# Re-staging of the projection phase across all five engines: finer interleaving, later pipeline stages and a double-buffered transposed input

A Trainium2 kernel in raw Bass, reviewed for correctness before it was run.

## The reference

~~~python
import numpy as np
import jax
import jax.numpy as jnp
def _softmax(x, axis=-1):
    return jax.nn.softmax(x, axis=axis)
def _gelu(x):
    return jax.nn.gelu(x, approximate=True)
def _silu(x):
    return jax.nn.silu(x)
def _sigmoid(x):
    return jax.nn.sigmoid(x)
def _layernorm(x, axis=-1, eps=1e-05):
    m = jnp.mean(x, axis=axis, keepdims=True)
    v = jnp.var(x, axis=axis, keepdims=True)
    return (x - m) / jnp.sqrt(v + eps)
def _scatter_add(tgt, idx, src, axis=0):
    return tgt.at[idx].add(src)
def _segment_sum(src, seg, n):
    return jax.ops.segment_sum(src, seg, n)
kernel_name = 'mk_macaron_d1_jaxref_r4_6227c6'
def setup_inputs(seed: int=0):
    np.random.seed(seed)
    _w = jnp.asarray
    def _L0_attn_setup():
        import jax, jax.numpy as jnp
        import numpy as np
        LAMBDA_0 = 1.0
        EPS = 1e-06
        key = jax.random.key(seed)
        ks = jax.random.split(key, 5)
        B, T, D, H = (4, 512, 256, 128)
        x = jax.random.normal(ks[0], (B, T, D), dtype=jnp.float32)
        Wq = jax.random.normal(ks[1], (H, D), dtype=jnp.float32) * D ** (-0.5)
        Wk = jax.random.normal(ks[2], (H, D), dtype=jnp.float32) * D ** (-0.5)
        Wv = jax.random.normal(ks[3], (H, D), dtype=jnp.float32) * D ** (-0.5)
        Wo = jax.random.normal(ks[4], (D, H), dtype=jnp.float32) * H ** (-0.5)
        bq = jnp.zeros((H,), jnp.float32)
        bk = jnp.zeros((H,), jnp.float32)
        bv = jnp.zeros((H,), jnp.float32)
        bo = jnp.zeros((D,), jnp.float32)
        return {'x': x, 'Wq': Wq, 'bq': bq, 'Wk': Wk, 'bk': bk, 'Wv': Wv, 'bv': bv, 'Wo': Wo, 'bo': bo}
    _L0_attn_in = _L0_attn_setup()
    def _L0_ffn_setup():
        import jax, jax.numpy as jnp
        import numpy as np
        EMB = 256
        FF = 4 * EMB
        def _ternary(w):
            scale = jnp.maximum(jnp.mean(jnp.abs(w)), 1e-08)
            w_t = jnp.clip(jnp.round(w / scale), -1.0, 1.0)
            return w + jax.lax.stop_gradient(w_t - w)
        key = jax.random.key(seed)
        kx, k1, k2, kb1, kb2 = jax.random.split(key, 5)
        x = jax.random.normal(kx, (4, 512, EMB), dtype=jnp.float32)
        lim1 = 1.0 / np.sqrt(EMB)
        lim2 = 1.0 / np.sqrt(FF)
        W1 = jax.random.uniform(k1, (FF, EMB), jnp.float32, -lim1, lim1)
        b1 = jax.random.uniform(kb1, (FF,), jnp.float32, -lim1, lim1)
        W2 = jax.random.uniform(k2, (EMB, FF), jnp.float32, -lim2, lim2)
        b2 = jax.random.uniform(kb2, (EMB,), jnp.float32, -lim2, lim2)
        return {'x': x, 'W1': W1, 'b1': b1, 'W2': W2, 'b2': b2}
    _L0_ffn_in = _L0_ffn_setup()
    _d = {'L0_attn_x': _L0_attn_in['x'], 'L0_attn_Wq': _L0_attn_in['Wq'], 'L0_attn_bq': _L0_attn_in['bq'], 'L0_attn_Wk': _L0_attn_in['Wk'], 'L0_attn_bk': _L0_attn_in['bk'], 'L0_attn_Wv': _L0_attn_in['Wv'], 'L0_attn_bv': _L0_attn_in['bv'], 'L0_attn_Wo': _L0_attn_in['Wo'], 'L0_attn_bo': _L0_attn_in['bo'], 'L0_ffn_W1': _L0_ffn_in['W1'], 'L0_ffn_b1': _L0_ffn_in['b1'], 'L0_ffn_W2': _L0_ffn_in['W2'], 'L0_ffn_b2': _L0_ffn_in['b2']}
    _x0 = _d['L0_attn_x']
    _d['L0_attn_x'] = jax.random.normal(jax.random.fold_in(jax.random.key(seed), 1), (8, 1024, 256), dtype=_x0.dtype)
    del _x0
    return _d
def reference(L0_attn_x, L0_attn_Wq, L0_attn_bq, L0_attn_Wk, L0_attn_bk, L0_attn_Wv, L0_attn_bv, L0_attn_Wo, L0_attn_bo, L0_ffn_W1, L0_ffn_b1, L0_ffn_W2, L0_ffn_b2):
    def _L0_attn_ref(x, Wq, bq, Wk, bk, Wv, bv, Wo, bo):
        import jax, jax.numpy as jnp
        import numpy as np
        LAMBDA_0 = 1.0
        EPS = 1e-06
        B, T, D = x.shape
        H = Wq.shape[0]
        Q = jnp.einsum('btd,hd->bth', x, Wq) + bq
        K = jnp.einsum('btd,hd->bth', x, Wk) + bk
        V = jnp.einsum('btd,hd->bth', x, Wv) + bv
        A0 = jnp.broadcast_to(jnp.eye(H, dtype=jnp.float32) / LAMBDA_0, (B, H, H))
        M0 = jnp.zeros((B, H, H), jnp.float32)
        def step(carry, qkv):
            A, M = carry
            q, k, v = qkv
            s_t = jnp.sum(k * q, axis=-1, keepdims=True)
            u = k / (jnp.linalg.norm(k, axis=-1, keepdims=True) + EPS)
            Au = jnp.einsum('bij,bj->bi', A, u)
            denom = 1.0 + jnp.sum(u * Au, axis=-1, keepdims=True)
            A = A - jnp.einsum('bi,bj->bij', Au, Au) / denom[..., None]
            z = Au / denom
            alpha = s_t * z
            M = M + jnp.einsum('bi,bj->bij', v, alpha)
            o = jnp.einsum('bij,bj->bi', M, q)
            return ((A, M), o)
        qkv = (jnp.swapaxes(Q, 0, 1), jnp.swapaxes(K, 0, 1), jnp.swapaxes(V, 0, 1))
        _, O = jax.lax.scan(step, (A0, M0), qkv)
        O = jnp.swapaxes(O, 0, 1)
        return jnp.einsum('bth,dh->btd', O, Wo) + bo
    def _L0_ffn_ref(x, W1, b1, W2, b2):
        import jax, jax.numpy as jnp
        import numpy as np
        EMB = 256
        FF = 4 * EMB
        def _ternary(w):
            scale = jnp.maximum(jnp.mean(jnp.abs(w)), 1e-08)
            w_t = jnp.clip(jnp.round(w / scale), -1.0, 1.0)
            return w + jax.lax.stop_gradient(w_t - w)
        h = jnp.einsum('bsd,fd->bsf', x, _ternary(W1)) + b1
        h = jax.nn.gelu(h, approximate=False)
        out = jnp.einsum('bsf,df->bsd', h, _ternary(W2)) + b2
        return out
    x = L0_attn_x
    x = x + 0.5 * _L0_ffn_ref(_layernorm(x, axis=-1), L0_ffn_W1, L0_ffn_b1, L0_ffn_W2, L0_ffn_b2)
    x = x + _L0_attn_ref(_layernorm(x, axis=-1), L0_attn_Wq, L0_attn_bq, L0_attn_Wk, L0_attn_bk, L0_attn_Wv, L0_attn_bv, L0_attn_Wo, L0_attn_bo)
    x = x + 0.5 * _L0_ffn_ref(_layernorm(x, axis=-1), L0_ffn_W1, L0_ffn_b1, L0_ffn_W2, L0_ffn_b2)
    return x
_drawn_inputs = setup_inputs
def setup_inputs(seed=0):
    import zlib
    import numpy as np
    out = dict(_drawn_inputs(seed))
    spreads = {'L0_attn_bq': (0.0, 0.1),
     'L0_attn_bk': (0.0, 0.1),
     'L0_attn_bv': (0.0, 0.1),
     'L0_attn_bo': (0.0, 2.0)}
    factors = {'L0_ffn_b1': 8.0, 'L0_ffn_b2': 200.0}
    for name, (base, spread) in spreads.items():
        noise = np.random.default_rng([zlib.crc32(name.encode()), seed]).standard_normal(out[name].shape)
        drawn = base * np.exp(spread * noise) if base else spread * noise
        out[name] = jnp.asarray(drawn.astype(out[name].dtype))
    for name, factor in factors.items():
        out[name] = (out[name] * factor).astype(out[name].dtype)
    return out
~~~

## The kernel before

This version passed the check below.

Parts that the change does not touch are left out, as marked.

~~~python
from contextlib import ExitStack
import concourse.bass as bass
from concourse import mybir
F32 = mybir.dt.float32
F16 = mybir.dt.float16
ALU = mybir.AluOpType
ACT = mybir.ActivationFunctionType
AX_X = mybir.AxisListType.X
P = 128
BATCH, T, D = 8, 1024, 256
H = 128
FF = 1024
DC = D // P
FC = FF // P
TOKENS = BATCH * T
BLOCK = 512
BT = BLOCK // P
NBLOCK = TOKENS // BLOCK
CHUNKS = T // P
NP = BATCH * CHUNKS
GROUP = 4
NG = NP // GROUP
LN_EPS = 1e-5
NORM_EPS = 1e-6
W = 32
RW = W // 2
NW = P // W
def wait(eng, sem, value):
    if not isinstance(value, int) or value > 0:
        eng.wait_ge(sem, value)
class Step:
    def __init__(self, pair, parity):
        self.pair, self.s, self.n = pair, parity, pair * 2 + parity
    def later(self, k):
        p = self.s + k
        return Step(self.pair + p // 2, p % 2)
def steps(eng, count, body, head=3, tail=1):
    for n in range(head):
        body(Step(n // 2, n % 2))
# ... lines 40 to 48 left out
def prepare(nc, ctx, a, c):
    def sb(name, shape, dt=F32):
        return ctx.enter_context(nc.sbuf_tensor(name, shape, dt))
# ... lines 52 to 61 left out
    with ExitStack() as own:
        def tmp(name, shape, dt=F32):
            return own.enter_context(nc.sbuf_tensor(name, shape, dt))
        def sem(name):
            return own.enter_context(nc.semaphore(name))
# ... lines 67 to 76 left out
        ps = own.enter_context(nc.psum_tensor("mean_psum", [P, 2], F32))
# ... lines 78 to 85 left out
        with nc.Block() as block:
# ... lines 87 to 118 left out
            def _(v):
# ... lines 120 to 124 left out
                for i in range(2):
                    v.wait_ge(abs_done, i + 1)
                    link(nc.vector.tensor_reduce(part[:, i], absw[:, i].rearrange("p (a b) -> p a b", b=64),
                                                 AX_X, ALU.add))
                    nc.vector.tensor_reduce(colsum[:, i:i + 1], part[:, i], AX_X, ALU.add).then_inc(sums_done, 1)
                v.wait_ge(mean_done, 1)
                link(nc.vector.tensor_scalar(thr[:, 0], ps[:], 1e-8, 0.5, ALU.max, ALU.mult))
# ... lines 132 to 142 left out
def feed_forward(nc, name, src, dst, c):
    x_v = src.rearrange("(n p t) d -> n p t d", p=P, t=BT)
    o_v = dst.rearrange("(n p t) d -> n p t d", p=P, t=BT)
    with ExitStack() as ctx:
        def sb(what, shape, dt=F32):
            return ctx.enter_context(nc.sbuf_tensor(f"{name}_{what}", shape, dt))
        def psum(what, shape, dt=F32):
            return ctx.enter_context(nc.psum_tensor(f"{name}_{what}", shape, dt))
        def sem(what):
            return ctx.enter_context(nc.semaphore(f"{name}_{what}"))
# ... lines 153 to 187 left out
        def two_ahead(st):
            return not isinstance(st.n, int) or st.n + 2 < NBLOCK
        def run(eng, step):
            steps(eng, NBLOCK, step, tail=3)
        with nc.Block() as block:
# ... lines 193 to 206 left out
            def _(v):
                def stats(st):
                    v.wait_ge(x_in[st.s], 16 * (st.pair + 1))
                    for t in range(BT):
                        i = nc.vector.bn_stats(bn[:, t], x[st.s][:, t])
# ... lines 212 to 237 left out
                def finish(st, t):
                    v.wait_ge(y_done, BT * st.n + t + 1)
                    if t == 0:
                        v.wait_ge(xb_done, st.n + 1)
                        wait(v, stored[st.s], st.pair * 16)
                    nc.vector.scalar_tensor_tensor(out=xo[st.s][:, t], in0=ps_y[t % 2][:], scalar=0.5,
                                                   in1=xb[st.s][:, t], op0=ALU.mult, op1=ALU.add
# ... lines 245 to 267 left out
            def _(pool):
                def rsqrt(st):
                    pool.wait_ge(stats_done, st.n + 1)
                    nc.gpsimd.tensor_tensor(ve[:], mv[:, :, 1], c.eps[:], ALU.add).then_inc(ve_done, 1)
                    pool.wait_ge(ve_done, st.n + 1)
                    wait(pool, xn_done, st.n)
                    nc.gpsimd.tensor_tensor(rstd[:], ve[:], c.minus_half[:], ALU.pow).then_inc(rstd_done, 1)
                def split(st):
                    pool.wait_ge(xh_done, st.n + 1)
                    wait(pool, tr_done, st.n)
                    nc.gpsimd.tensor_tensor(xl[:], xn[:], xh[:], ALU.subtract).then_inc(xl_done, 1)
                def add_bias(st):
                    pool.wait_ge(x_in[st.s], 16 * (st.pair + 1))
                    wait(pool, xo_done, BT * (st.n - 1)) if not is_first(st) else None
                    nc.gpsimd.tensor_tensor(xb[st.s][:], x[st.s][:],
                                            c.hb2[:].unsqueeze(1).to_broadcast([P, BT, D]),
                                            ALU.add).then_inc(xb_done, 1)
                def step(st):
                    if not is_last(st, NBLOCK):
# ... lines 287 to 295 left out
            def _(act):
# ... lines 297 to 300 left out
                def gelu(st, f):
# ... lines 302 to 305 left out
                    nc.scalar.activation(ps_h[f % 4][:], ps_h[f % 4][:], ACT.Gelu,
                                         bias=c.b1[:, f:f + 1]).then_inc(g_done, 1)
                def store(st):
                    wait(act, xo_done, BT * (st.n + 1))
                    act.dma_start(o_v[st.n], xo[st.s][:]).then_inc(stored[st.s], 16)
                def step(st):
                    late = st.later(-2)
                    for f in range(FC):
                        gelu(st, f)
                        if f == 2 and not (isinstance(st.n, int) and st.n < 2):
                            store(late)
                        if f == 0 and not is_last(st, NBLOCK):
                            high(st.later(1))
                high(Step(0, 0))
# ... lines 320 to 325 left out
            def _(pe):
                def turn(st):
# ... lines 328 to 330 left out
                    for i, part in enumerate((xh, xl)):
                        for d in range(DC):
                            for t in range(BT):
                                ins = nc.tensor.transpose(ps_t[i][:, d, t * P:(t + 1) * P],
                                                          part[:, t, d * P:(d + 1) * P], c.ident16[:])
                    ins.then_inc(tr_done, 1)
                def first_product(st, f):
                    if f == 0:
                        pe.wait_ge(xT_done, 2 * (st.n + 1))
                    if not (is_first(st) and f < 4):
                        pe.wait_ge(hl_done, FC * st.n + f - 3)
                    k = 0
                    for d in range(DC):
                        for part in (xTh, xTl):
                            ins = nc.tensor.matmul(ps_h[f % 4][:], c.w1[:, d, f * P:(f + 1) * P], part[st.s][:, d],
                                                   start=(k == 0), stop=(k == 2 * DC - 1))
                            k += 1
                    ins.then_inc(h_done, 1)
                def second_product(st, t, half):
                    if t == 0 and half == 0:
                        pe.wait_ge(hl_done, FC * (st.n + 1))
                    if half == 0 and not (is_first(st) and t < 2):
                        pe.wait_ge(xo_done, BT * st.n + t - 1)
                    for f in range(half * FC // 2, (half + 1) * FC // 2):
                        for part in (hh, hl):
                            ins = nc.tensor.matmul(ps_y[t % 2][:], part[st.s][:, f, t * P:(t + 1) * P], c.w2[:, f],
                                                   start=(f == 0 and part is hh), stop=(f == FC - 1 and part is hl))
                    if half:
                        ins.then_inc(y_done, 1)
                def step(st):
                    first, last, prev = is_first(st), is_last(st, NBLOCK), st.later(-1)
                    for f in range(FC):
                        first_product(st, f)
                        if not first and f > 0:
                            second_product(prev, (f - 1) // 2, (f - 1) % 2)
                        if f == 5 and not last:
                            turn(st.later(1))
                    if not first:
# ... lines 369 to 371 left out
                for t in range(BT):
                    for half in range(2):
                        second_product(Step((NBLOCK - 1) // 2, (NBLOCK - 1) % 2), t, half)
def project(nc, x1, m, c, a):
    HC = CHUNKS // 2
    NSTEP = 2 * BATCH
    x_v = x1.rearrange("(n c t) d -> n t c d", c=HC, t=P)
    qT_v, uT_v, vs_v = (y.rearrange("(c b) i j -> b i c j", b=BATCH) for y in (m.qT, m.uT, m.vs))
    with ExitStack() as ctx:
        def sb(what, shape, dt=F32):
            return ctx.enter_context(nc.sbuf_tensor(f"proj_{what}", shape, dt))
        def psum(what, shape, dt=F32):
            return ctx.enter_context(nc.psum_tensor(f"proj_{what}", shape, dt))
        def sem(what):
            return ctx.enter_context(nc.semaphore(f"proj_{what}"))
        w = sb("wqkv", [P, DC, 3 * H])
        bias = sb("bqkv", [P, 3 * H])
        x = [sb(f"x{s}", [P, HC, D]) for s in range(2)]
        bn = sb("bn", [P, HC, 6])
        gate = sb("gate", [P, 1])
        mv = sb("mean_var", [P, HC, 2])
        ve = sb("var_eps", [P, HC])
        rstd = sb("rstd", [P, HC])
        xn = sb("xn", [P, HC, D])
        aT = sb("aT", [P, HC, DC, P])
        qkv = [sb(f"qkv{s}", [P, HC, 3 * H]) for s in range(2)]
        junk = sb("junk", [P, HC, H])
        junk_v = sb("junk_v", [P, HC, H])
        ksq = sb("k_squared", [P, HC])
        kq = sb("k_dot_q", [P, HC])
        norm = sb("k_norm", [P, HC])
        norm_eps = sb("k_norm_eps", [P, HC])
        rnorm = sb("k_norm_inverse", [P, HC])
        u = [sb(f"u{s}", [P, HC, H]) for s in range(2)]
        vs = [sb(f"v_scaled{s}", [P, HC, H]) for s in range(2)]
        qT = [sb(f"qT{s}", [P, HC, P]) for s in range(2)]
        uT = [sb(f"uT{s}", [P, HC, P]) for s in range(2)]
        ps_a = psum("ps_a", [P, HC, DC, P])
        ps_q = [psum(f"ps_q{i}", [P, 512]) for i in range(2)]
        ps_x = [psum(f"ps_x{i}", [P, HC, P]) for i in range(2)]
        ps_p = psum("ps_p", [P, HC, P])
        w_in = sem("w_in")
        x_in = [sem(f"x_in{s}") for s in range(2)]
# ... lines 415 to 421 left out
        ta_done = sem("ta_done")
        aT_done = sem("aT_done")
        q_done = sem("q_done")
        qkv_done = sem("qkv_done")
        ksq_done = sem("ksq_done")
        kq_done = sem("kq_done")
        norm_done = sem("norm_done")
        norm_eps_done = sem("norm_eps_done")
        rnorm_done = sem("rnorm_done")
        u_done = sem("u_done")
        vs_done = sem("vs_done")
        tx_done = sem("tx_done")
        qT_done = sem("qT_done")
        uT_done = sem("uT_done")
        p_done = sem("p_done")
        kk_done = sem("kk_done")
        stored = [sem(f"stored{s}") for s in range(2)]
        def stage(st, lag, what):
            at = st.later(lag)
            if not isinstance(at.n, int) or 0 <= at.n < NSTEP:
                what(at)
        def run(eng, step):
            steps(eng, NSTEP + 2, step, head=5, tail=3)
        with nc.Block() as block:
            @block.sync
            def _(sp):
                def load(st):
                    if not (isinstance(st.n, int) and st.n < 2):
                        wait(sp, xn_done, st.n - 1)
                    sp.dma_start(x[st.s][:], x_v[st.n]).then_inc(x_in[st.s], 16)
                def store(st):
                    lo, hi = HC * st.s, HC * st.s + HC
                    sp.wait_ge(vs_done, st.n + 1)
                    sp.dma_start(vs_v[st.pair, :, lo:hi], vs[st.s][:]).then_inc(stored[st.s], 16)
                    sp.wait_ge(qT_done, st.n + 1)
                    sp.dma_start(qT_v[st.pair, :, lo:hi], qT[st.s][:]).then_inc(stored[st.s], 16)
                    sp.wait_ge(uT_done, st.n + 1)
                    sp.dma_start(uT_v[st.pair, :, lo:hi], uT[st.s][:]).then_inc(stored[st.s], 16)
                def step(st):
                    stage(st, 1, load)
                    stage(st, -2, store)
                sp.dma_start(w[:], a["WqkvT"].rearrange("(c p) n -> p c n", p=P)).then_inc(w_in, 16)
                sp.dma_start(bias[:], a["bqkv"].partition_broadcast(P)).then_inc(w_in, 16)
                load(Step(0, 0))
                run(sp, step)
                for s in range(2):
                    sp.wait_ge(stored[s], 48 * NSTEP // 2)
            @block.vector
            def _(v):
                def stats(st):
                    v.wait_ge(x_in[st.s], 16 * (st.pair + 1))
                    for t in range(HC):
                        i = nc.vector.bn_stats(bn[:, t], x[st.s][:, t])
                    i.then_inc(bn_done, 1)
                    v.wait_ge(bn_done, st.n + 1)
                    wait(v, rstd_done, st.n)
                    nc.vector.memset(gate[:], 0.0)
                    for t in range(HC):
                        i = nc.vector.bn_aggr(mv[:, t], bn[:, t])
                    i.then_inc(stats_done, 1)
                def normalise(st):
                    v.wait_ge(rstd_done, st.n + 1)
                    wait(v, ta_done, st.n)
                    for t in range(HC):
                        i = nc.vector.tensor_scalar(xn[:, t], x[st.s][:, t], mv[:, t, 0:1], rstd[:, t:t + 1],
                                                    ALU.subtract, ALU.mult)
                    i.then_inc(xn_done, 1)
                def add_bias(st, half):
                    if not half and not is_first(st):
                        wait(v, tx_done, st.n - 1)
                        wait(v, vs_done, st.n - 1)
                        wait(v, u_done, st.n - 1)
                    for j in range(2 * half, 2 * half + 2):
                        v.wait_ge(q_done, HC * st.n + j + 1)
                        nc.vector.tensor_tensor(qkv[st.s][:, j], ps_q[j % 2][:, :3 * H], bias[:],
                                                ALU.add).then_inc(qkv_done, 1)
                def k_dot_q(st):
                    v.wait_ge(qkv_done, HC * (st.n + 1))
                    wait(v, vs_done, st.n)
                    for j in range(HC):
                        i = nc.vector.tensor_tensor_reduce(junk_v[:, j], qkv[st.s][:, j, 0:H],
                                                           qkv[st.s][:, j, H:2 * H],
                                                           1.0, 0.0, ALU.mult, ALU.add, kq[:, j:j + 1])
                    i.then_inc(kq_done, 1)
                def invert_norm(st):
                    v.wait_ge(norm_done, st.n + 1)
                    wait(v, u_done, st.n)
                    nc.vector.tensor_scalar(norm_eps[:], norm[:], NORM_EPS, None, ALU.add).then_inc(norm_eps_done, 1)
                    v.wait_ge(norm_eps_done, st.n + 1)
                    nc.vector.reciprocal(rnorm[:], norm_eps[:]).then_inc(rnorm_done, 1)
                def prefix(st):
                    v.wait_ge(p_done, st.n + 1)
                    for j in range(HC):
                        chunk = HC * st.s + j
                        if chunk == CHUNKS - 1:
                            nc.vector.memset(gate[:], 0.0).then_inc(kk_done, 1)
                            break
                        wait(v, kk_done, HC * st.n + j)
                        nc.vector.tensor_tensor(m.KK[:, bass.ds(st.pair + (chunk + 1) * BATCH, 1), :],
                                                ps_p[:, j:j + 1], m.KK[:, bass.ds(st.pair + chunk * BATCH, 1), :],
                                                ALU.add).then_inc(kk_done, 1)
                def step(st):
                    stage(st, 0, stats)
                    stage(st, -1, lambda x: add_bias(x, 0))
                    stage(st, 0, normalise)
                    stage(st, -1, lambda x: add_bias(x, 1))
                    stage(st, -1, k_dot_q)
                    stage(st, -2, prefix)
                    stage(st, -1, invert_norm)
                for b in range(BATCH):
                    i = nc.vector.tensor_copy(m.KK[:, b], c.ident[:])
                i.then_inc(kk_start, 1)
                v.wait_ge(kk_start, 1)
                v.wait_ge(w_in, 32)
                run(v, step)
            @block.gpsimd
            def _(pool):
                def rsqrt(st):
                    pool.wait_ge(stats_done, st.n + 1)
                    nc.gpsimd.tensor_tensor(ve[:], mv[:, :, 1], c.eps[:], ALU.add).then_inc(ve_done, 1)
                    pool.wait_ge(ve_done, st.n + 1)
                    wait(pool, xn_done, st.n)
                    nc.gpsimd.tensor_tensor(rstd[:], ve[:], c.minus_half[:], ALU.pow).then_inc(rstd_done, 1)
                def root(st):
                    pool.wait_ge(ksq_done, st.n + 1)
                    wait(pool, norm_eps_done, st.n)
                    nc.gpsimd.tensor_tensor(norm[:], ksq[:], c.plus_half[:], ALU.pow).then_inc(norm_done, 1)
                def scale_v(st):
                    pool.wait_ge(kq_done, st.n + 1)
                    wait(pool, stored[st.s], 48 * st.pair)
                    nc.gpsimd.tensor_tensor(vs[st.s][:], qkv[st.s][:, :, 2 * H:],
                                            kq[:].unsqueeze(2).to_broadcast([P, HC, H]),
                                            ALU.mult).then_inc(vs_done, 1)
                def step(st):
                    stage(st, 0, rsqrt)
                    stage(st, -1, root)
                    stage(st, -1, scale_v)
                nc.gpsimd.memset(m.Tn[:], 0.0)
                nc.gpsimd.memset(m.Tt[:], 0.0)
                for i in range(2):
                    nc.gpsimd.memset(m.R[i][:], 0.0)
                nc.gpsimd.memset(m.lane_ident[:], 0.0).then_inc(lane_zero, 1)
                pool.wait_ge(lane_zero, 1)
                for h in range(2):
                    half = m.lane_ident[h * NP:(h + 1) * NP]
                    nc.gpsimd.affine_select(out=half, in_=half, compare_op=ALU.not_equal, fill=1.0, base=h,
                                            pattern=[[2, RW], [-1, W]], channel_multiplier=0).then_inc(lane_zero, 1)
                pool.wait_ge(lane_zero, 3)
                run(pool, step)
            @block.scalar
            def _(act):
                def copy_aT(st):
                    act.wait_ge(ta_done, st.n + 1)
                    wait(act, q_done, HC * st.n)
                    for i in range(2):
                        nc.scalar.activation(aT[:, 2 * i:2 * i + 2], ps_a[:, 2 * i:2 * i + 2],
                                             ACT.Copy).then_inc(aT_done, 1)
                def square(st):
                    wait(act, norm_done, st.n)
                    for j in range(HC):
                        act.wait_ge(qkv_done, HC * st.n + j + 1)
                        i = nc.scalar.activation(junk[:, j], qkv[st.s][:, j, H:2 * H], ACT.Square,
                                                 accum_out=ksq[:, j:j + 1])
                    i.then_inc(ksq_done, 1)
                def scale_u(st):
                    act.wait_ge(rnorm_done, st.n + 1)
                    if not is_first(st):
                        wait(act, p_done, st.n - 1)
                    for j in range(HC):
                        i = nc.scalar.activation(u[st.s][:, j], qkv[st.s][:, j, H:2 * H], ACT.Copy,
                                                 scale=rnorm[:, j:j + 1])
                    i.then_inc(u_done, 1)
                def copy_qu(st):
                    act.wait_ge(tx_done, st.n + 1)
                    wait(act, stored[st.s], 48 * st.pair)
                    nc.scalar.activation(qT[st.s][:], ps_x[0][:], ACT.Copy).then_inc(qT_done, 1)
                    nc.scalar.activation(uT[st.s][:], ps_x[1][:], ACT.Copy).then_inc(uT_done, 1)
                def step(st):
                    stage(st, -1, square)
                    stage(st, 0, copy_aT)
                    stage(st, -2, copy_qu)
                    stage(st, -1, scale_u)
                run(act, step)
            @block.tensor
            def _(pe):
                def turn_a(st):
                    pe.wait_ge(xn_done, st.n + 1)
                    wait(pe, aT_done, 2 * st.n)
                    for j in range(HC):
                        for d in range(DC):
                            i = nc.tensor.transpose(ps_a[:, j, d], xn[:, j, d * P:(d + 1) * P], c.ident[:])
                    i.then_inc(ta_done, 1)
                def products(st):
                    pe.wait_ge(aT_done, 2 * (st.n + 1))
                    for j in range(HC):
                        if not (is_first(st) and j < 2):
                            pe.wait_ge(qkv_done, HC * st.n + j - 1)
                        for d in range(DC):
                            i = nc.tensor.matmul(ps_q[j % 2][:, :3 * H], aT[:, j, d], w[:, d],
                                                 start=(d == 0), stop=(d == DC - 1))
                        i.then_inc(q_done, 1)
                def turn_qu(st):
                    pe.wait_ge(u_done, st.n + 1)
                    wait(pe, qT_done, st.n)
                    wait(pe, uT_done, st.n)
                    for j in range(HC):
                        nc.tensor.transpose(ps_x[0][:, j], qkv[st.s][:, j, 0:H], c.ident[:])
                        i = nc.tensor.transpose(ps_x[1][:, j], u[st.s][:, j], c.ident[:])
                    i.then_inc(tx_done, 1)
                def squares(st):
                    wait(pe, kk_done, HC * st.n)
                    for j in range(HC):
                        i = nc.tensor.matmul(ps_p[:, j], u[st.s][:, j], u[st.s][:, j], start=True, stop=True)
                    i.then_inc(p_done, 1)
                def step(st):
                    stage(st, -1, products)
                    stage(st, 0, turn_a)
                    stage(st, -2, turn_qu)
                    stage(st, -2, squares)
                pe.wait_ge(w_in, 32)
                run(pe, step)
LEAF_IN, LEAF_OUT, TURN_N, SCHUR, FIRST, ROWS, COLUMNS = (
    "leaf in", "leaf out", "turn n", "schur", "first", "rows", "columns")
PLAN = [(LEAF_IN, 0, 32), (LEAF_OUT, 0, 32), (SCHUR, 0, 32),
        (LEAF_IN, 32, 32), (TURN_N, 0, 32), (FIRST, 0, 32), (LEAF_OUT, 32, 32), (COLUMNS, 0, 32), (SCHUR, 0, 64),
        (LEAF_IN, 64, 32), (TURN_N, 32, 32), (ROWS, 0, 32), (FIRST, 0, 64), (LEAF_OUT, 64, 32), (SCHUR, 64, 32),
        (LEAF_IN, 96, 32), (TURN_N, 64, 32), (FIRST, 64, 32), (LEAF_OUT, 96, 32), (COLUMNS, 64, 32)]
END = {"rows": [(TURN_N, 96, 32), (ROWS, 64, 32), (ROWS, 0, 64)], "columns": [(COLUMNS, 0, 64)]}
BANKS = 6
def groups_of(w):
    n = 512 // w
    return n, NP // n
def bank_users(kind, w):
    count = groups_of(w)[1]
# ... lines 656 to 672 left out
def factorise(nc, name, end, m, c):
    plan = PLAN + END[end]
    fills = Fills(plan)
    with ExitStack() as ctx:
        def sb(what, shape, dt=F32):
            return ctx.enter_context(nc.sbuf_tensor(f"{name}_{what}", shape, dt))
        def psum(what, shape, dt=F32):
            return ctx.enter_context(nc.psum_tensor(f"{name}_{what}", shape, dt))
        def sem(what):
            return ctx.enter_context(nc.semaphore(f"{name}_{what}"))
        KK, Tn, Tt, dinv, ndinv = m.KK, m.Tn, m.Tt, m.dinv, m.ndinv
        prod = sb("rank_one", [P, RW, W])
        mult = [sb(f"multipliers{i}", [P, W]) for i in range(2)]
        dl = sb("lane_dinv", [P, W])
        Y = [sb(f"Y{i}", [P, 512]) for i in range(2)]
        YV = {w: sb(f"Yd_and_V{w}", [P, NP, w]) for w in (32, 64)}
        ps_lane = psum("ps_lane", [P, 2, 512])
        M = ps_lane[:].rearrange("p a (b x) -> p (a b) x", x=2 * W)
# ... lines 691 to 706 left out
        with nc.Block() as block:
            @block.vector
            def _(v):
# ... lines 710 to 714 left out
                def leaf(index, o):
                    r = leaf_number(o)
                    R = m.R[r % 2]
# ... lines 718 to 734 left out
                    for j in range(W - 1):
# ... lines 736 to 761 left out
                        if n:
                            v.wait_ge(chain, product)
                            note(nc.vector.tensor_tensor(M[:, r0:r0 + 1, window], M[:, r0:r0 + 1, window],
                                                         prod[:, :1], ALU.add))
# ... lines 766 to 770 left out
                def leaf_out(index, o):
# ... lines 772 to 774 left out
                    nc.vector.tensor_scalar(ndinv[span(o, W)], ps[n % BANKS][0:W, 0:NP], -1.0, None,
                                            ALU.mult).then_inc(dve_emptied, 1)
                def schur(index, o, w):
                    n, count = groups_of(w)
                    b1, b2 = span(o, w), span(o + w, w)
                    def scale(g):
                        pr = slice(g * n, g * n + n)
                        v.wait_ge(act_emptied, fills.emptied(fills.start[index] + y_fill(g) + 1, "act"))
                        nc.vector.tensor_tensor(YV[w][b1, pr], Y[g % 2][b1].rearrange("i (p j) -> i p j", p=n),
                                                ndinv[b1, pr].unsqueeze(2).to_broadcast([w, n, w]),
                                                ALU.mult).then_inc(yd_done, 1)
                    def update(g):
                        pr = slice(g * n, g * n + n)
                        fill = fills.start[index] + s_fill(g, count)
                        v.wait_ge(filled, fill + 1)
                        nc.vector.tensor_tensor(KK[b2, pr, b2],
                                                ps[fill % BANKS][b2].rearrange("i (p j) -> i p j", p=n),
                                                KK[b2, pr, b2], ALU.add).then_inc(dve_emptied, 1)
                    v.wait_ge(dve_emptied, fills.emptied(fills.start[index], "dve"))
                    scale(0)
# ... lines 795 to 855 left out
            def _(pe):
# ... lines 857 to 892 left out
                def schur(index, first, o, w):
# ... lines 894 to 905 left out
                    for g in range(count):
# ... lines 907 to 915 left out
                        i.then_inc(filled, 1)
                def products(first, w, at, left, right):
                    n, count = groups_of(w)
                    all_emptied(first)
# ... lines 920 to 942 left out
def gram(nc, m, c):
    uT_v, UA_v = (y.rearrange("(g k) i j -> g i k j", k=GROUP) for y in (m.uT, m.UA))
    with ExitStack() as ctx:
        def sb(what, shape, dt=F32):
            return ctx.enter_context(nc.sbuf_tensor(f"gram_{what}", shape, dt))
        def psum(what):
            return [ctx.enter_context(nc.psum_tensor(f"gram_{what}{i}", [P, GROUP, P], F32)) for i in range(2)]
        def sem(what):
            return ctx.enter_context(nc.semaphore(f"gram_{what}"))
# ... lines 952 to 961 left out
        with nc.Block() as block:
# ... lines 963 to 988 left out
            def _(v):
                def scale(st):
                    if not is_first(st):
                        wait(v, a_done, st.n - 1)
                    nc.vector.tensor_tensor(Td[st.s][:], m.Tn[:, bass.ds(st.n * GROUP, GROUP), :],
                                            m.dinv[:, bass.ds(st.n * GROUP, GROUP)].unsqueeze(2).to_broadcast(group),
                                            ALU.mult).then_inc(td_done, 1)
                def copy_w(st):
                    v.wait_ge(w_done, st.n + 1)
# ... lines 998 to 1001 left out
                def add_identity(st):
                    v.wait_ge(g_done, st.n + 1)
                    nc.vector.tensor_tensor(m.KK[:, bass.ds(st.n * GROUP, GROUP), :], ps_g[st.s][:],
                                            c.ident[:].unsqueeze(1).to_broadcast(group),
                                            ALU.add).then_inc(kk_done, 1)
                def step(st):
                    if not is_last(st, NG):
# ... lines 1009 to 1016 left out
            def _(act):
                def copy_a(st):
                    act.wait_ge(a_done, st.n + 1)
                    if not is_first(st):
                        wait(act, w_done, st.n - 1)
                    nc.scalar.activation(A[st.s][:], ps_a[st.s][:], ACT.Copy).then_inc(A_done, 1)
                def copy_ua(st):
                    act.wait_ge(u_done, st.n + 1)
                    wait(act, stored[st.s], 16 * st.pair)
                    nc.scalar.activation(UA[st.s][:], ps_u[st.s][:], ACT.Copy).then_inc(UA_done, 1)
                def step(st):
# ... lines 1028 to 1035 left out
            def _(pe):
# ... lines 1037 to 1044 left out
                def times_u(st):
                    pe.wait_ge(ua_in[st.s], 16 * (st.pair + 1))
                    pe.wait_ge(A_done, st.n + 1)
                    if not is_first(st):
# ... lines 1049 to 1051 left out
                    i.then_inc(w_done, 1)
                def products(st):
                    pe.wait_ge(ub_in[st.s], 16 * (st.pair + 1))
                    pe.wait_ge(W_done, st.n + 1)
                    if not is_first(st):
                        wait(pe, kk_done, st.n - 1)
                        wait(pe, UA_done, st.n - 1)
                    for k in range(GROUP):
# ... lines 1060 to 1073 left out
def outputs(nc, x1, x2, m, c, a):
    x_v, o_v = (y.rearrange("(b c t) d -> c t b d", b=BATCH, t=P) for y in (x1, x2))
    UA_v, qT_v, vs_v = (y.rearrange("(g k) i j -> g i k j", k=GROUP) for y in (m.UA, m.qT, m.vs))
    with ExitStack() as ctx:
        def sb(what, shape, dt=F32):
            return ctx.enter_context(nc.sbuf_tensor(f"out_{what}", shape, dt))
        def psum(what, shape):
            return ctx.enter_context(nc.psum_tensor(f"out_{what}", shape, F32))
        def sem(what):
            return ctx.enter_context(nc.semaphore(f"out_{what}"))
# ... lines 1084 to 1101 left out
        with nc.Block() as block:
# ... lines 1103 to 1124 left out
            def _(pool):
                def scale_v(st):
                    pool.wait_ge(v_in[st.s], 16 * (st.pair + 1))
                    pool.wait_ge(dcol_done, st.n + 1)
                    if not is_first(st):
                        wait(pool, m_done, st.n - 1)
                    nc.gpsimd.tensor_tensor(vd[st.s][:], v0[st.s][:], dcol[st.s][:].unsqueeze(2).to_broadcast(group),
                                            ALU.mult).then_inc(vd_done, 1)
                def add_bias(st):
                    pool.wait_ge(x_in[st.s], 16 * (st.pair + 1))
                    if not is_first(st):
                        wait(pool, xo_done, st.n - 1)
                    nc.gpsimd.tensor_tensor(xb[st.s][:], x[st.s][:], bo[:].unsqueeze(1).to_broadcast(wide),
                                            ALU.add).then_inc(xb_done, 1)
                def step(st):
                    if not is_last(st, NG):
# ... lines 1141 to 1146 left out
            def _(v):
# ... lines 1148 to 1152 left out
                def mask(st):
# ... lines 1154 to 1156 left out
                    nc.vector.tensor_tensor(sc[st.s][:], ps_s[:], c.causal[:].unsqueeze(1).to_broadcast(group),
                                            ALU.mult).then_inc(sc_done, 1)
                def update(st):
                    v.wait_ge(m_done, st.n + 1)
                    nc.vector.tensor_tensor(M[st.s][:], ps_m[:], M[st.s][:], ALU.add).then_inc(M_done, 1)
                def residual(st):
                    v.wait_ge(r_done, st.n + 1)
                    v.wait_ge(xb_done, st.n + 1)
                    wait(v, stored[st.s], 16 * st.pair)
                    nc.vector.tensor_tensor(xo[st.s][:], ps_r[:], xb[st.s][:], ALU.add).then_inc(xo_done, 1)
                def step(st):
                    if not is_last(st, NG):
# ... lines 1169 to 1203 left out
            def _(pe):
                def z_product(st):
                    pe.wait_ge(UA_in[st.s], 16 * (st.pair + 1))
                    wait(pe, zT_done, st.n)
                    for k in range(GROUP):
# ... lines 1209 to 1211 left out
                def scores(st):
                    pe.wait_ge(zT_done, st.n + 1)
                    pe.wait_ge(q_in[st.s], 16 * (st.pair + 1))
                    wait(pe, sc_done, st.n)
                    for k in range(GROUP):
# ... lines 1217 to 1258 left out
def macaron(nc, a, out):
    def dram(name, shape):
        return nc.dram_tensor(name, shape, F32, kind="Internal").ap()
# ... lines 1262 to 1264 left out
    with ExitStack() as ctx:
# ... lines 1266 to 1268 left out
        with ExitStack() as own:
            m.KK, m.Tn, m.Tt = (own.enter_context(nc.sbuf_tensor(n, [P, NP, P], F32)) for n in ("KK", "Tn", "Tt"))
            m.dinv, m.ndinv = (own.enter_context(nc.sbuf_tensor(n, [P, NP], F32)) for n in ("dinv", "minus_dinv"))
            m.R = [own.enter_context(nc.sbuf_tensor(f"lane_rows{i}", [P, W, 2 * W], F32)) for i in range(2)]
            m.lane_ident = own.enter_context(nc.sbuf_tensor("lane_ident", [P, RW, W], F32))
# ... lines 1274 to 1279 left out
def kernel(**inputs):
# ... lines 1281 to 1298 left out
    for k, v in laid.items():
        arrays[f"in_{k}"] = np.ascontiguousarray(v)
        aps[k] = nc.dram_tensor(f"in_{k}", v.shape, _mybir.dt.from_np(v.dtype), kind="ExternalInput").ap()
    out = nc.dram_tensor("out_x", (TOKENS, D), F32, kind="ExternalOutput").ap()
# ... lines 1303 to 1306 left out
~~~

## The change

The projection phase is rescheduled so that its engines wait less on each other. Statistics and rsqrt run one step ahead, while inverse norm and u-scaling move one step later. The prefix sums move to lag -3, and bias, dot, square, product and prefix work is split per chunk and interleaved. `aT` gets two buffers so that ScalarE can fill the next step while TensorE still multiplies the current one. The step count and tail grow by one to drain the deeper pipeline.

~~~diff
--- before.py
+++ after.py
@@ -392,9 +392,9 @@
         mv = sb("mean_var", [P, HC, 2])
         ve = sb("var_eps", [P, HC])
         rstd = sb("rstd", [P, HC])
         xn = sb("xn", [P, HC, D])
-        aT = sb("aT", [P, HC, DC, P])
+        aT = [sb(f"aT{s}", [P, HC, DC, P]) for s in range(2)]
         qkv = [sb(f"qkv{s}", [P, HC, 3 * H]) for s in range(2)]
         junk = sb("junk", [P, HC, H])
         junk_v = sb("junk_v", [P, HC, H])
         ksq = sb("k_squared", [P, HC])
@@ -440,9 +440,9 @@
             at = st.later(lag)
             if not isinstance(at.n, int) or 0 <= at.n < NSTEP:
                 what(at)
         def run(eng, step):
-            steps(eng, NSTEP + 2, step, head=5, tail=3)
+            steps(eng, NSTEP + 3, step, head=5, tail=4)
         with nc.Block() as block:
             @block.sync
             def _(sp):
                 def load(st):
@@ -485,55 +485,70 @@
                     for t in range(HC):
                         i = nc.vector.tensor_scalar(xn[:, t], x[st.s][:, t], mv[:, t, 0:1], rstd[:, t:t + 1],
                                                     ALU.subtract, ALU.mult)
                     i.then_inc(xn_done, 1)
-                def add_bias(st, half):
-                    if not half and not is_first(st):
+                def add_bias(st, j):
+                    if j == 0 and not is_first(st):
                         wait(v, tx_done, st.n - 1)
                         wait(v, vs_done, st.n - 1)
                         wait(v, u_done, st.n - 1)
-                    for j in range(2 * half, 2 * half + 2):
-                        v.wait_ge(q_done, HC * st.n + j + 1)
-                        nc.vector.tensor_tensor(qkv[st.s][:, j], ps_q[j % 2][:, :3 * H], bias[:],
-                                                ALU.add).then_inc(qkv_done, 1)
-                def k_dot_q(st):
-                    v.wait_ge(qkv_done, HC * (st.n + 1))
-                    wait(v, vs_done, st.n)
-                    for j in range(HC):
-                        i = nc.vector.tensor_tensor_reduce(junk_v[:, j], qkv[st.s][:, j, 0:H],
-                                                           qkv[st.s][:, j, H:2 * H],
-                                                           1.0, 0.0, ALU.mult, ALU.add, kq[:, j:j + 1])
-                    i.then_inc(kq_done, 1)
+                    v.wait_ge(q_done, HC * st.n + j + 1)
+                    nc.vector.tensor_tensor(qkv[st.s][:, j], ps_q[j % 2][:, :3 * H], bias[:],
+                                            ALU.add).then_inc(qkv_done, 1)
+                def k_dot_q(st, j):
+                    v.wait_ge(qkv_done, HC * st.n + j + 1)
+                    if j == 0:
+                        wait(v, vs_done, st.n)
+                    i = nc.vector.tensor_tensor_reduce(junk_v[:, j], qkv[st.s][:, j, 0:H],
+                                                       qkv[st.s][:, j, H:2 * H],
+                                                       1.0, 0.0, ALU.mult, ALU.add, kq[:, j:j + 1])
+                    if j == HC - 1:
+                        i.then_inc(kq_done, 1)
                 def invert_norm(st):
                     v.wait_ge(norm_done, st.n + 1)
                     wait(v, u_done, st.n)
                     nc.vector.tensor_scalar(norm_eps[:], norm[:], NORM_EPS, None, ALU.add).then_inc(norm_eps_done, 1)
                     v.wait_ge(norm_eps_done, st.n + 1)
                     nc.vector.reciprocal(rnorm[:], norm_eps[:]).then_inc(rnorm_done, 1)
-                def prefix(st):
-                    v.wait_ge(p_done, st.n + 1)
-                    for j in range(HC):
-                        chunk = HC * st.s + j
-                        if chunk == CHUNKS - 1:
-                            nc.vector.memset(gate[:], 0.0).then_inc(kk_done, 1)
-                            break
-                        wait(v, kk_done, HC * st.n + j)
-                        nc.vector.tensor_tensor(m.KK[:, bass.ds(st.pair + (chunk + 1) * BATCH, 1), :],
-                                                ps_p[:, j:j + 1], m.KK[:, bass.ds(st.pair + chunk * BATCH, 1), :],
-                                                ALU.add).then_inc(kk_done, 1)
-                def step(st):
-                    stage(st, 0, stats)
-                    stage(st, -1, lambda x: add_bias(x, 0))
+                def prefix(st, j):
+                    if j == 0:
+                        v.wait_ge(p_done, st.n + 1)
+                    chunk = HC * st.s + j
+                    if chunk == CHUNKS - 1:
+                        nc.vector.memset(gate[:], 0.0).then_inc(kk_done, 1)
+                        return
+                    wait(v, kk_done, HC * st.n + j)
+                    nc.vector.tensor_tensor(m.KK[:, bass.ds(st.pair + (chunk + 1) * BATCH, 1), :],
+                                            ps_p[:, j:j + 1], m.KK[:, bass.ds(st.pair + chunk * BATCH, 1), :],
+                                            ALU.add).then_inc(kk_done, 1)
+                def step(st):
+                    def bias_(j):
+                        stage(st, -1, lambda x: add_bias(x, j))
+                    def dot(j):
+                        stage(st, -1, lambda x: k_dot_q(x, j))
+                    def sums(j):
+                        stage(st, -3, lambda x: prefix(x, j))
                     stage(st, 0, normalise)
-                    stage(st, -1, lambda x: add_bias(x, 1))
-                    stage(st, -1, k_dot_q)
-                    stage(st, -2, prefix)
-                    stage(st, -1, invert_norm)
+                    bias_(0)
+                    stage(st, -2, invert_norm)
+                    sums(0)
+                    bias_(1)
+                    sums(1)
+                    stage(st, 1, stats)
+                    bias_(2)
+                    sums(2)
+                    dot(0)
+                    dot(1)
+                    sums(3)
+                    dot(2)
+                    bias_(3)
+                    dot(3)
                 for b in range(BATCH):
                     i = nc.vector.tensor_copy(m.KK[:, b], c.ident[:])
                 i.then_inc(kk_start, 1)
                 v.wait_ge(kk_start, 1)
                 v.wait_ge(w_in, 32)
+                stats(Step(0, 0))
                 run(v, step)
             @block.gpsimd
             def _(pool):
                 def rsqrt(st):
@@ -552,11 +567,12 @@
                     nc.gpsimd.tensor_tensor(vs[st.s][:], qkv[st.s][:, :, 2 * H:],
                                             kq[:].unsqueeze(2).to_broadcast([P, HC, H]),
                                             ALU.mult).then_inc(vs_done, 1)
                 def step(st):
-                    stage(st, 0, rsqrt)
+                    stage(st, 1, rsqrt)
                     stage(st, -1, root)
                     stage(st, -1, scale_v)
+                rsqrt(Step(0, 0))
                 nc.gpsimd.memset(m.Tn[:], 0.0)
                 nc.gpsimd.memset(m.Tt[:], 0.0)
                 for i in range(2):
                     nc.gpsimd.memset(m.R[i][:], 0.0)
@@ -571,19 +587,21 @@
             @block.scalar
             def _(act):
                 def copy_aT(st):
                     act.wait_ge(ta_done, st.n + 1)
-                    wait(act, q_done, HC * st.n)
+                    if not is_first(st):
+                        wait(act, q_done, HC * (st.n - 1))
                     for i in range(2):
-                        nc.scalar.activation(aT[:, 2 * i:2 * i + 2], ps_a[:, 2 * i:2 * i + 2],
+                        nc.scalar.activation(aT[st.s][:, 2 * i:2 * i + 2], ps_a[:, 2 * i:2 * i + 2],
                                              ACT.Copy).then_inc(aT_done, 1)
-                def square(st):
-                    wait(act, norm_done, st.n)
-                    for j in range(HC):
-                        act.wait_ge(qkv_done, HC * st.n + j + 1)
-                        i = nc.scalar.activation(junk[:, j], qkv[st.s][:, j, H:2 * H], ACT.Square,
-                                                 accum_out=ksq[:, j:j + 1])
-                    i.then_inc(ksq_done, 1)
+                def square(st, j):
+                    if j == 0:
+                        wait(act, norm_done, st.n)
+                    act.wait_ge(qkv_done, HC * st.n + j + 1)
+                    i = nc.scalar.activation(junk[:, j], qkv[st.s][:, j, H:2 * H], ACT.Square,
+                                             accum_out=ksq[:, j:j + 1])
+                    if j == HC - 1:
+                        i.then_inc(ksq_done, 1)
                 def scale_u(st):
                     act.wait_ge(rnorm_done, st.n + 1)
                     if not is_first(st):
                         wait(act, p_done, st.n - 1)
@@ -596,12 +614,17 @@
                     wait(act, stored[st.s], 48 * st.pair)
                     nc.scalar.activation(qT[st.s][:], ps_x[0][:], ACT.Copy).then_inc(qT_done, 1)
                     nc.scalar.activation(uT[st.s][:], ps_x[1][:], ACT.Copy).then_inc(uT_done, 1)
                 def step(st):
-                    stage(st, -1, square)
+                    def squares(j):
+                        stage(st, -1, lambda x: square(x, j))
+                    squares(0)
+                    stage(st, -2, scale_u)
                     stage(st, 0, copy_aT)
+                    squares(1)
+                    squares(2)
                     stage(st, -2, copy_qu)
-                    stage(st, -1, scale_u)
+                    squares(3)
                 run(act, step)
             @block.tensor
             def _(pe):
                 def turn_a(st):
@@ -610,17 +633,17 @@
                     for j in range(HC):
                         for d in range(DC):
                             i = nc.tensor.transpose(ps_a[:, j, d], xn[:, j, d * P:(d + 1) * P], c.ident[:])
                     i.then_inc(ta_done, 1)
-                def products(st):
-                    pe.wait_ge(aT_done, 2 * (st.n + 1))
-                    for j in range(HC):
-                        if not (is_first(st) and j < 2):
-                            pe.wait_ge(qkv_done, HC * st.n + j - 1)
-                        for d in range(DC):
-                            i = nc.tensor.matmul(ps_q[j % 2][:, :3 * H], aT[:, j, d], w[:, d],
-                                                 start=(d == 0), stop=(d == DC - 1))
-                        i.then_inc(q_done, 1)
+                def product(st, j):
+                    if j == 0:
+                        pe.wait_ge(aT_done, 2 * (st.n + 1))
+                    if not (is_first(st) and j < 2):
+                        pe.wait_ge(qkv_done, HC * st.n + j - 1)
+                    for d in range(DC):
+                        i = nc.tensor.matmul(ps_q[j % 2][:, :3 * H], aT[st.s][:, j, d], w[:, d],
+                                             start=(d == 0), stop=(d == DC - 1))
+                    i.then_inc(q_done, 1)
                 def turn_qu(st):
                     pe.wait_ge(u_done, st.n + 1)
                     wait(pe, qT_done, st.n)
                     wait(pe, uT_done, st.n)
@@ -633,11 +656,16 @@
                     for j in range(HC):
                         i = nc.tensor.matmul(ps_p[:, j], u[st.s][:, j], u[st.s][:, j], start=True, stop=True)
                     i.then_inc(p_done, 1)
                 def step(st):
-                    stage(st, -1, products)
+                    def products(*js):
+                        for j in js:
+                            stage(st, -1, lambda x: product(x, j))
+                    products(0, 1)
                     stage(st, 0, turn_a)
+                    products(2)
                     stage(st, -2, turn_qu)
+                    products(3)
                     stage(st, -2, squares)
                 pe.wait_ge(w_in, 32)
                 run(pe, step)
 LEAF_IN, LEAF_OUT, TURN_N, SCHUR, FIRST, ROWS, COLUMNS = (
~~~

## The check

The check is the build for the chip, then a run in the instruction-level simulator with its race detector on. The run must end, and the outputs must be finite and agree with the reference within bounds. The ways it can end:

A. it passes
B. a data race: two accesses to the same memory (SBUF, PSUM or DRAM) that nothing orders, a PSUM bank conflict among them
C. a semaphore race: a wait that different increments can meet, or an increment or clear that is not ordered with a wait and can change what the wait sees
D. deadlock or hang: instructions wait on each other for ever, whether the build finds the cycle, the simulator stops, or the run times out
E. NaN or inf turns up in an output or on the way
F. wrong values: finite, but they differ from the reference by more than the check allows
G. a read of memory that was never written or still holds another tile's data, or an access out of bounds
H. the build refuses the kernel: no space, an operand or instruction that the hardware rules do not allow, or a check of the builder such as low-precision accumulation
I. the chip stops the program with an error

## The review, before the run

Notation: N is the outer step and n the token step. HC=4, NSTEP=16, so N runs 0..18.

**Trip counts.** With head 5, tail 4 and count 19, the middle is still n=5..14, ten steps, as before. In the symbolic part lag +1 reaches at most 15 and lag -3 at least 2. The tail runs `invert_norm(15)` at N=17 and `prefix(15)` at N=18. `stats(0)` and `rsqrt(0)` run once in the preludes. Safe.

**`aT[s]`.** `copy_aT(n)` waits for `q_done` at `HC * (st.n - 1)`, so products 0..n-2 are finished. `product(n,0)` waits for `aT_done` 2(n+1). `ps_a` is guarded by `aT_done` 2n. Safe.

**`ps_q`.** `product(n,j)` waits for `qkv_done` 4n+j-1, which is the bias add two chunks earlier and the last reader of that bank. Safe.

**`qkv[s]`.** The j=0 waits on `tx_done`, `vs_done` and `u_done` at n-1 cover every reader of n-2. Squares precede `scale_u` on ScalarE. Safe.

**`ps_p`, `KK`.** Each `prefix(n,j)` increments `kk_done` once, including the chunk-7 memset. `squares(n+1)` needs 4(n+1), and reads of `KK` wait for 4n+j. Safe.

**`mv`, `bn`, `rstd`, `xn`.** `normalise(N)` precedes `stats(N+1)`. The `bn_done` wait inside stats proves that `normalise(N)` finished before `bn_aggr` rewrites `mv`. `rstd` waits for `xn_done`, and `xn` for `ta_done`. Safe.

**`ksq`, `norm`, `norm_eps`, `rnorm`, `kq`, `junk`, `junk_v`, `u`, `vs`, `qT`, `uT`.** The waits still name the right counts at the new lags. For example, `scale_u(N-2)` needs `p_done` N-3, which is `squares(N-4)`. Safe.

**Deadlock.** In step N TensorE runs product 0,1(N-1), turn_a(N), product 2, turn_qu(N-2), product 3, squares(N-2).
- Product 2 needs bias 0.
- turn_qu needs `scale_u(N-2)`, which needs `invert_norm(N-2)`, placed right after bias 0.
- squares needs prefix 3(N-3), which VectorE issues before bias 3.
- `stats(N+1)` needs load(N+1), which sits behind store(N-3); that store depends only on step N-1 work.

No cycle was found.

**Space and numerics.** The second `aT` costs 4 KiB per partition, for roughly 183 KiB in total. PSUM stays at seven banks. The arithmetic is unchanged. Interleaved Copy activations do not disturb Square's per-instruction `accum_out`.

**Least trusted: `gate`.** This single [P,1] tile is written in two places on VectorE: in `stats`, and in `prefix` when `chunk == CHUNKS - 1`.

In the old step, `normalise(N)` lay between them. Its `rstd_done` wait depends on `stats_done`, so the first memset was proven complete. The new order is `stats(N+1)`, bias 2, prefix 2, dot 0, dot 1, then prefix 3, which issues `nc.vector.memset(gate[:], 0.0).then_inc(kk_done, 1)` with no wait of its own.

Take N=4, with `stats(5)` and `prefix(1,3)`. The waits in between are:
- bias 2: `q_done` 15, from product 2 of step 3, which depends only on bias 0 and `normalise(4)`.
- prefix 2: `kk_done` 6, from prefix 1, issued before stats.
- dot 0: `qkv_done` 13 and `vs_done` 3, both earlier.
- dot 1: `qkv_done` 14, from bias 1, also before stats.

None follows the memset in `stats(5)`. Dot 2, whose wait on bias 2 would prove it, comes after `sums(3)`. The same pair recurs at every even N from 4 to 14.

The two writes share an engine and store the same zero, so values cannot go wrong. The question is whether the detector accepts program order. The Trainium skill's VectorE page ("VectorE: DVE Perf Modes") says that the drain between operations does not make a same-engine read-after-write safe; it does not settle write-after-write.

The code suggests strictness. Discarded outputs get a slot per j (`junk[:, j]`, `junk_v[:, j]`). `invert_norm` waits for `u_done` before rewriting `norm_eps`, earlier than `rnorm` alone requires. Every other same-engine reuse examined is covered by a semaphore. No line closes this one.

Chances: A 0.40, B 0.51, C 0.02, D 0.03, E 0.005, F 0.01, G 0.01, H 0.01, I 0.005.

Forecast: B

## The result

The version failed with a data race.

~~~text
RaceCondition: Single-core race (core 0)
WRITE(proj_gate) without proper synchronization with prior op WRITE(proj_gate) which is DVE instruction #572, but this WRITE is only synchronized with DVE instructions through #571.
Prior Instruction I-2531 : DVE Memset wait:S[proj_rstd_done]>=5 out=[dt.float32@proj_gate_set:[[1, 128], [1, 1]]] mode=Const constant=0 
Current Instruction I-2545 : DVE Memset out=[dt.float32@proj_gate_set:[[1, 128], [1, 1]]] mode=Const constant=0  update:S[proj_kk_done]++1
~~~

## The repair

A later version passed the same check. Against the failing version:

~~~diff
--- before.py
+++ after.py
@@ -382,19 +382,19 @@
             return ctx.enter_context(nc.sbuf_tensor(f"proj_{what}", shape, dt))
         def psum(what, shape, dt=F32):
             return ctx.enter_context(nc.psum_tensor(f"proj_{what}", shape, dt))
         def sem(what):
             return ctx.enter_context(nc.semaphore(f"proj_{what}"))
         w = sb("wqkv", [P, DC, 3 * H])
         bias = sb("bqkv", [P, 3 * H])
         x = [sb(f"x{s}", [P, HC, D]) for s in range(2)]
         bn = sb("bn", [P, HC, 6])
-        gate = sb("gate", [P, 1])
+        gate, no_sum = sb("gate", [P, 1]), sb("no_sum", [P, 1])
         mv = sb("mean_var", [P, HC, 2])
         ve = sb("var_eps", [P, HC])
         rstd = sb("rstd", [P, HC])
         xn = sb("xn", [P, HC, D])
         aT = [sb(f"aT{s}", [P, HC, DC, P]) for s in range(2)]
         qkv = [sb(f"qkv{s}", [P, HC, 3 * H]) for s in range(2)]
         junk = sb("junk", [P, HC, H])
         junk_v = sb("junk_v", [P, HC, H])
         ksq = sb("k_squared", [P, HC])
@@ -508,19 +508,19 @@
                     wait(v, u_done, st.n)
                     nc.vector.tensor_scalar(norm_eps[:], norm[:], NORM_EPS, None, ALU.add).then_inc(norm_eps_done, 1)
                     v.wait_ge(norm_eps_done, st.n + 1)
                     nc.vector.reciprocal(rnorm[:], norm_eps[:]).then_inc(rnorm_done, 1)
                 def prefix(st, j):
                     if j == 0:
                         v.wait_ge(p_done, st.n + 1)
                     chunk = HC * st.s + j
                     if chunk == CHUNKS - 1:
-                        nc.vector.memset(gate[:], 0.0).then_inc(kk_done, 1)
+                        nc.vector.memset(no_sum[:], 0.0).then_inc(kk_done, 1)
                         return
                     wait(v, kk_done, HC * st.n + j)
                     nc.vector.tensor_tensor(m.KK[:, bass.ds(st.pair + (chunk + 1) * BATCH, 1), :],
                                             ps_p[:, j:j + 1], m.KK[:, bass.ds(st.pair + chunk * BATCH, 1), :],
                                             ALU.add).then_inc(kk_done, 1)
                 def step(st):
                     def bias_(j):
                         stage(st, -1, lambda x: add_bias(x, j))
                     def dot(j):
~~~

## Which parts matter

Each of these was run through the same check:

- only the part of the repair at lines 391 to 391 (from `gate = sb("gate", [P, 1])`) of the failing version: failed with a data race, as before

## Why

**The lines.** VectorE writes the `[P, 1]` tile `gate` in two places. `stats` writes it after `wait(v, rstd_done, st.n)`, with `nc.vector.memset(gate[:], 0.0)`. `prefix` writes it when `chunk == CHUNKS - 1`, with `nc.vector.memset(gate[:], 0.0).then_inc(kk_done, 1)`, and returns before its `kk_done` wait. The change did not add these writes. It reordered the work so that no wait between them proves the first one complete.

**Which trip.** The prior write carries `wait:S[proj_rstd_done]>=5`. That value is `st.n`, so this is `stats(5)`, which `stage(st, 1, stats)` issues in step 4. The next `gate` write in VectorE code order is the one that updates `kk_done`. It is `prefix` of token step 1 with j=3, where the chunk is 4·1+3 = 7. `sums(3)` issues it in the same step 4 through lag -3.

**Why nothing orders them.** Between the two memsets VectorE passes these waits in step 4:
- `bias_(2)` waits for `q_done` 4·3+2+1 = 15. Product 2 of token step 3 needs `qkv_done` 13, met by bias 0. In TensorE order it follows `turn_a(4)`, which needs `normalise(4)`. VectorE issued both before `stats(5)`.
- `sums(2)` waits for `kk_done` 4·1+2 = 6, met by `sums(1)`, also issued before `stats(5)`.
- `dot(0)` and `dot(1)` wait for `qkv_done` 13 and 14, met by biases 0 and 1, and `dot(0)` for `vs_done` 3. All are earlier than `stats(5)`.

The most recent VectorE instruction that any wait before the second memset proves complete is the last `bn_stats` of `stats(5)`, through `v.wait_ge(bn_done, st.n + 1)`. It stands directly before the memset. That fits the message: synchronised through #571, while the prior write is #572. The identification of #571 is inferred from code order.

**Why the old version passed.** There `normalise` of the same step stood between `stats` and `prefix`. It waits for `rstd_done` at `st.n + 1`. `rsqrt` raises that only after `stats_done`, which the last `bn_aggr` raises after the memset. In the new order the `normalise` that consumes `stats(N+1)` comes one step later. By the same count the pair recurs at every even step from 4 to 14. The tool reported one occurrence.

The opposite direction is safe. The `stats` memset always follows the `bn_done` wait, and that wait covers all earlier VectorE work.

**The repair.** `prefix` now writes `no_sum` instead of `gate`, so the two memsets no longer touch the same bytes. This removes the conflict rather than hiding it, although it adds no ordering. The memset still raises `kk_done`, so each token step still gives four increments. Writes to `no_sum` are two steps apart, with completed waits between them.

The declaration `gate, no_sum = sb("gate", [P, 1]), sb("no_sum", [P, 1])` is needed only so that the name exists. Run alone, it failed with the race as before. The memset line is therefore the effective part. Without the declaration its name would be undefined (not run).

The doubled `aT`, the longer tail and the new lags of `scale_u` and `invert_norm` stay in the version that passed and have no part in the fault.

Placing `sums(3)` after `dot(2)` should also order the writes, because `dot(2)` waits for `qkv_done` 15, which bias 2 raises after the memset. This was not run.

## On a chip

Harm on a chip is unlikely: both writes come from VectorE, both store 0.0, and no printed line of `project` reads `gate`, so either order leaves the same bytes. This rests on the code. The Trainium skill's VectorE page warns that the drain does not make a same-engine read-after-write safe, but it does not settle the case of two writes to the same bytes, and nothing shown tests this pair on hardware.

## The review in hindsight

The review was right, and about the same two instructions. The deciding step was to list every writer of `gate` and then go through each wait between "`stats(5)` and `prefix(1,3)`" at N=4, working out which earlier VectorE instruction each one proves complete. It ended with "None follows the memset in `stats(5)`", which is what the tool reported. It also saw why the old order was safe, through `normalise(N)` and its `rstd_done` wait.

The open question was whether the detector accepts program order on one engine, and the review left A at 0.40 for that reason. It took its answer from the kernel's own habits, such as the per-j slots of `junk_v`. The message settles it: the detector wants proof of completion even for two writes of the same constant by VectorE. No real flaw shows in the steps that led to the forecast.

## What to carry to other kernels

When work is moved between pipeline stages, list every writer of each scratch or dummy tile as well as the data buffers, and find the completed wait that separates each neighbouring pair in the new order. In this run the race detector did not accept VectorE program order, even for two identical constant writes to a tile that no printed line reads. A wait counts only if the increment it needs comes from that write or from later work that proves it complete. A separate dummy tile for each purpose removes the hazard between the purposes without adding a wait, but the successive writes to each such tile still have to be checked in the same way.
